# A change to a kernel

A Trainium2 kernel in raw Bass. Each change is traced through the code before it is run; then its result is given, and at the end why.

## The inputs

From the reference program:

~~~python
kernel_name = 'mk_prb_d1_jaxref_r4_b363d1'
_drawn_inputs = setup_inputs
def setup_inputs(seed: int=0):
    np.random.seed(seed)
    _w = jnp.asarray
    def _L0_attn_setup():
        import jax, jax.numpy as jnp
        import numpy as np
        BSZ, L, D, N = (2, 512, 256, 16)
        key = jax.random.key(seed)
        ks = jax.random.split(key, 6)
        x = jax.random.normal(ks[0], (BSZ, L, D), dtype=jnp.float32)
        A = -0.5 - 0.5 * jax.random.uniform(ks[1], (D, N), dtype=jnp.float32)
        s = 1.0 / np.sqrt(D)
        W_delta = jax.random.normal(ks[2], (D, D), dtype=jnp.float32) * s
        delta_bias = jnp.zeros((D,), dtype=jnp.float32)
        W_B = jax.random.normal(ks[3], (D * N, D), dtype=jnp.float32) * s
        W_C = jax.random.normal(ks[4], (D * N, D), dtype=jnp.float32) * s
        return {'x': x, 'A': A, 'W_delta': W_delta, 'delta_bias': delta_bias, 'W_B': W_B, 'W_C': W_C}
    _L0_attn_in = _L0_attn_setup()
    def _L0_ffn_setup():
        import jax, jax.numpy as jnp
        import numpy as np
        E = 8
        K = 2
        D = 256
        P = 1024
        key = jax.random.key(seed)
        ks = jax.random.split(key, 8)
        s = lambda fan_in: 1.0 / np.sqrt(fan_in)
        x = jax.random.normal(ks[0], (2, 512, D), dtype=jnp.float32)
        W1 = jax.random.normal(ks[1], (E, D, P), dtype=jnp.float32) * s(D)
        b1 = jax.random.normal(ks[2], (E, P), dtype=jnp.float32) * 0.01
        W2 = jax.random.normal(ks[3], (E, P, D), dtype=jnp.float32) * s(P)
        b2 = jax.random.normal(ks[4], (E, D), dtype=jnp.float32) * 0.01
        Wr = jax.random.normal(ks[5], (D, E), dtype=jnp.float32) * s(D)
        br = jax.random.normal(ks[6], (E,), dtype=jnp.float32) * 0.01
        return {'x': x, 'W1': W1, 'b1': b1, 'W2': W2, 'b2': b2, 'Wr': Wr, 'br': br}
    _L0_ffn_in = _L0_ffn_setup()
    _d = {'L0_attn_x': _L0_attn_in['x'], 'L0_attn_A': _L0_attn_in['A'], 'L0_attn_W_delta': _L0_attn_in['W_delta'], 'L0_attn_delta_bias': _L0_attn_in['delta_bias'], 'L0_attn_W_B': _L0_attn_in['W_B'], 'L0_attn_W_C': _L0_attn_in['W_C'], 'L0_ffn_W1': _L0_ffn_in['W1'], 'L0_ffn_b1': _L0_ffn_in['b1'], 'L0_ffn_W2': _L0_ffn_in['W2'], 'L0_ffn_b2': _L0_ffn_in['b2'], 'L0_ffn_Wr': _L0_ffn_in['Wr'], 'L0_ffn_br': _L0_ffn_in['br']}
    _x0 = _d['L0_attn_x']
    _d['L0_attn_x'] = jax.random.normal(jax.random.fold_in(jax.random.key(seed), 1), (2, 2048, 256), dtype=_x0.dtype)
    del _x0
    return _d
def setup_inputs(seed=0):
    import zlib
    import numpy as np
    out = dict(_drawn_inputs(seed))
    spreads = {'L0_attn_delta_bias': (0.0, 0.1)}
    factors = {'L0_ffn_b1': 38.052, 'L0_ffn_b2': 25.632, 'L0_ffn_br': 5.714}
    for name, (base, spread) in spreads.items():
        noise = np.random.default_rng([zlib.crc32(name.encode()), seed]).standard_normal(out[name].shape)
        drawn = base * np.exp(spread * noise) if base else spread * noise
        out[name] = jnp.asarray(drawn.astype(out[name].dtype))
    for name, factor in factors.items():
        out[name] = (out[name] * factor).astype(out[name].dtype)
    return out
~~~

## The kernel

This version passes the check below. Parts that the changes do not touch are left out, as marked.

~~~python
from contextlib import ExitStack
import concourse.bass as bass
import concourse.mybir as mybir
from concourse.alu_op_type import AluOpType as ALU
F32 = mybir.dt.float32
F16 = mybir.dt.float16
I32 = mybir.dt.int32
U32 = mybir.dt.uint32
ACT = mybir.ActivationFunctionType
AX = mybir.AxisListType
P = 128
B, L, D = 2, 2048, 256
T = B * L
N = 16
E = 8
F = 1024
KC = D // P
FC = F // P
NT = T // P
CH = 512
CT = CH // P
NCH = T // CH
RCH = L // CH
EPS = 1e-5
WSCALE = 64.0
BT = 256
BS = BT // P
NBLK = 2 * T // BT + E - 1
# ... lines 29 to 31 left out
TILES = KC * N
PIECE = 1024
NPIECE = 4
META = 4
class Chain:
    def __init__(self, eng, sem):
        self.eng, self.sem, self.n = eng, sem, 0
    def run(self, ins):
        self.n += 1
        ins.then_inc(self.sem, 1)
        self.eng.wait_ge(self.sem, self.n)
def project_z(nc, keep, out, c, done):
    for hf in range(KC):
        k = 0
        for kc in range(KC):
            for a, b in ((0, 0), (0, 1), (1, 0)):
                k += 1
                ins = nc.tensor.matmul(out[hf][:], keep["Wd"][:, a, kc, hf * P:(hf + 1) * P],
# ... lines 50 to 52 left out
def softplus_parts(nc, act, keep, src, z_ready, z_count, chain, chain_at, taken, ln_done):
    act.wait_ge(z_ready, z_count)
    for hf in range(KC):
        bias = keep["dbias"][:, hf:hf + 1]
        nc.scalar.activation(keep["zt"][:, hf], src[hf][:], ACT.Abs, scale=1.0 / WSCALE, bias=bias).then_inc(chain, 1)
        ins = nc.scalar.activation(keep["rel"][:, hf], src[hf][:], ACT.Relu, scale=1.0 / WSCALE, bias=bias)
# ... lines 59 to 64 left out
def prologue(nc, io, keep, banks, ctx):
    def sb(name, shape, dt):
        return ctx.enter_context(nc.sbuf_tensor(name, shape, dt))
    def sem(name):
        return ctx.enter_context(nc.semaphore(name))
    GN = 2
    GW = GN * D
# ... lines 72 to 132 left out
    xT = keep["xT"]
# ... lines 134 to 141 left out
    before = sb("before", [P, E], F32)
    nblk = sb("nblk", [P, E], F32)
# ... lines 144 to 149 left out
    def xt_at(part, kc, i, par, lo=0, n=CH):
# ... lines 151 to 155 left out
    block = ctx.enter_context(nc.Block())
    @block.sync
    def _(sp):
# ... lines 159 to 166 left out
        with sp.Fori(0, NG // 2) as i:
            for par in range(2):
                at = i * (2 * GW) + par * GW
# ... lines 170 to 178 left out
    def _(pool):
# ... lines 180 to 206 left out
        def c_low(i):
            for par in range(2):
                pool.wait_ge(c_hi, i * 2 + (par + 1))
                at = i * (2 * GW) + par * GW
# ... lines 211 to 221 left out
    def _(act):
# ... lines 223 to 230 left out
        def weight_group(i, par):
            at = i * (2 * GW) + par * GW
# ... lines 233 to 258 left out
    def _(dve):
        v = nc.vector
        dve.sem_inc(b_lo, 2)
        for par, kc in ((0, 1), (1, 0), (1, 1)):
# ... lines 263 to 270 left out
        ch = Chain(dve, stat_chain)
        ch.n = NT
# ... lines 273 to 292 left out
        def normalise(i):
            for par in range(2):
                dve.wait_ge(row_lo, i * 2 + (par + 1))
                for q in range(CT):
                    t = i * (2 * CT) + (par * CT + q)
                    ins = v.tensor_scalar(xcur[:, par, q, :], xall[:, bass.ds(t, 1), 0:D].rearrange("p a b -> p (a b)"),
# ... lines 299 to 301 left out
        def weights_and_copy(i, ahead):
            for par in range(2):
                at = i * (2 * GW) + par * GW
# ... lines 305 to 336 left out
        ch.run(v.tensor_tensor_scan(cs[:].rearrange("p e i -> p (e i)"), one_r[:], M[:].rearrange("p e i -> p (e i)"),
                                    0.0, ALU.mult, ALU.add))
        last = cs[:, :, NT - 1]
        ch.run(v.memset(before[:, 0:1], 0.0))
        ch.run(v.tensor_copy(before[:, 1:E], cs[:, 0:E - 1, NT - 1]))
        ch.run(v.tensor_tensor(rowc[:], last, before[:], ALU.subtract))
        dve.sem_inc(cnt_ready, 1)
        ch.run(v.tensor_tensor(cs[:], cs[:], M[:], ALU.subtract))
        dve.wait_ge(cnt_sum, 1)
        earlier, total = banks[7][:, 0:E], banks[7][:, E:2 * E]
# ... lines 347 to 352 stand in the diff
        ch.run(v.tensor_tensor(off[:], off[:], before[:], ALU.subtract))
        ch.run(v.tensor_tensor(cs[:], cs[:], off[:].unsqueeze(2).broadcast_to([P, E, NT]), ALU.add))
        for k, oh in ((0, oh1), (1, oh2)):
            ch.run(v.tensor_tensor(tmp[:], oh[:], cs[:].rearrange("p e i -> p i e"), ALU.mult))
            ch.run(v.tensor_reduce(slotf[:, k, :], tmp[:], AX.X, ALU.add))
        ch.run(v.tensor_copy(keep["slot"][:], slotf[:]))
        ch.run(v.tensor_copy(xall[:, :, D + 1], slotf[:, 0, :]))
        ch.run(v.tensor_tensor(cmpe[:], endb[:].unsqueeze(1).broadcast_to([P, NBLK, E]),
                               blk[:].unsqueeze(2).broadcast_to([P, NBLK, E]), ALU.is_le))
        ch.run(v.tensor_reduce(ebf[:], cmpe[:], AX.X, ALU.add))
# ... lines 363 to 370 left out
    def _(pe):
        mm = nc.tensor.matmul
        pe.wait_ge(consts, 3)
        pe.wait_ge(wd_lo, 2)
        with pe.Fori(0, NCH // 2) as i:
            for par in range(2):
# ... lines 377 to 379 left out
                for kc in range(KC):
                    for b in range(2):
                        for q in range(CT):
                            t = bass.ds(i * (2 * CT) + (par * CT + q), 1)
                            ins = nc.tensor.transpose(turned_parts(par, kc)[:, b, q * P:(q + 1) * P],
                                                      rows[:, t, b, kc * P:(kc + 1) * P].squeeze(1), ident16[:])
                    ins.then_inc(xt_ready, 1)
            for par in range(2):
                for done in xt_done[par]:
                    pe.wait_ge(done, i + 2)
                for q in range(CT):
                    n = 0
                    for kc in range(KC):
                        for a, b in ((0, 0), (0, 1), (1, 0), (1, 1)):
                            n += 1
                            ins = mm(banks[6][:, bass.ds(i * (2 * CT * E) + (par * CT + q) * E, E)],
                                     xt_at(a, kc, i, par, q * P, P), Wr[:, b, kc, :],
                                     start=(n == 1), stop=(n == 4 * KC))
                ins.then_inc(sc_ready, 1)
        project_z(nc, keep, banks[4:6], 0, z_ready)
        pe.wait_ge(cnt_ready, 1)
        mm(banks[7][:, 0:E], tri[:], rowc[:], start=True, stop=True)
# ... lines 402 to 427 stand in the diff
ROW_AT = {quiet(c * TILES + 21 + 16 * hf): (c, hf) for c in range(NCH) for hf in range(KC) if (c, hf) < (NCH - 1, 1)}
def turn_bank_uses():
    order = []
    for g in range(TILE_N):
        if g in ROW_AT:
# ... lines 433 to 440 stand in the diff
    for g in range(TILE_N):
        allowed = always + ([spare] if g < E0 - 2 or g >= E_END else [])
        pick = min(allowed, key=lambda k: last.get(k, -1))
        bank.append(pick)
# ... lines 445 to 469 stand in the diff
def scan_and_experts(nc, io, keep, banks, ctx):
    def sb(name, shape, dt):
# ... lines 472 to 519 stand in the diff
    B_ready = sem("B_ready")
    C_ready = sem("C_ready")
    ux_done = sem("ux_done")
    h_done = sem("h_done")
    hc_done = sem("hc_done")
    c_taken = sem("c_taken")
    state_saved = sem("state_saved")
    x32_done = sem("x32_done")
    z_chain = sem("z_chain")
    ln_done = sem("ln_done")
    delta_done = sem("delta_done")
    piece_in = [sem(f"piece_in{k}") for k in range(W_BUF)]
# ... lines 532 to 538 stand in the diff
    y_made = sem("y_made")
    y_taken = sem("y_taken")
    y_weighted = sem("y_weighted")
    w1_in = sem("w1_in")
    w2_in = sem("w2_in")
    xb_in = [sem("xb_in0"), sem("xb_in1")]
    H_done = sem("H_done")
    gelu_done = sem("gelu_done")
    hi_done = sem("hi_done")
    lo_done = sem("lo_done")
    consts_set = sem("consts_set")
    second_set = sem("second_set")
    w_moved = sem("w_moved")
# ... lines 552 to 564 stand in the diff
    def tile(g):
        return g // TILES, g % TILES // N, g % N
    def products(g):
        return g + 1 - (g // N + 1)
    def chunk_tokens(c):
        return slice(c * CT, (c + 1) * CT)
    block = ctx.enter_context(nc.Block())
# ... lines 572 to 580 stand in the diff
                fc = (pc - KC) * (FC // 2)
                sp.dma_start(wst[:, r, :].rearrange("p (c d) -> p c d", d=D),
# ... lines 583 to 597 stand in the diff
        def load_w2(b):
            ex = expert_of(sp, keep, b)
            if b >= 1:
# ... lines 601 to 606 stand in the diff
            sp.dma_start(b2[:, b % 2], io["b2"][bass.ds(ex, 1), :].broadcast_to([P, D])).then_inc(w2_in, 16)
        def load_slots(b):
            if b >= 2:
                sp.wait_ge(turn_made, USE["turn", b - 2] + 1)
                sp.wait_ge(w_set, b - 1)
                sp.wait_ge(target_set, b - 1)
            sp.dma_start(xb32[:, b % 2], xs_v[:, b]).then_inc(xb_in[b % 2], 16)
        for k in range(W_BUF):
# ... lines 615 to 641 stand in the diff
        for c in range(NCH - 1):
            if c != NCH // 2 - 1 and c != NCH - 2:
                continue
            lo, hi = (0, (c + 1) * CH) if c < NCH // 2 else (NCH // 2 * CH, (c + 1) * CH)
            sp.dma_start(io["out"].rearrange("b l d -> (b l) d")[lo:hi, :],
                         acc_rows[lo:hi, :]).then_inc(out_done, 16)
        sp.wait_ge(turn_taken, len(USE) + 1)
        sp.dma_start(io["out_tok"][:, LAST_ROWS, :], base[:]).then_inc(out_done, 16)
        sp.wait_ge(out_done, 3 * 16)
    @block.scalar
    def _(act):
# ... lines 653 to 669 left out
        def scale_piece(k):
            r = k % W_BUF
            act.wait_ge(piece_in[r], (k // W_BUF + 1) * 16)
            nc.scalar.activation(wst[:, r, :], wst[:, r, :], ACT.Copy, scale=WSCALE).then_inc(p_scaled, 1)
        def high_piece(k):
            if k >= HL_BUF:
                act.wait_ge(piece_out[k % HL_BUF], k // HL_BUF * 16)
            act.wait_ge(p_scaled, k + 1)
            nc.scalar.activation(whl[:, k % HL_BUF, 0, :], wst[:, k % W_BUF, :], ACT.Copy).then_inc(p_hi, 1)
        def take_z(c, hf):
            part = (c - 1) * KC + hf
            if part >= 1:
                act.wait_ge(delta_done, part)
            act.wait_ge(turn_made, USE["z", c, hf] + 1)
            bias = keep["dbias"][:, hf:hf + 1]
            nc.scalar.activation(zt[:], Tps[:], ACT.Abs, scale=1.0 / WSCALE, bias=bias).then_inc(z_chain, 1)
            nc.scalar.activation(rel[:], Tps[:], ACT.Relu, scale=1.0 / WSCALE, bias=bias).then_inc(turn_taken, 1)
            act.wait_ge(z_chain, part * 2 + 1)
# ... lines 688 to 699 stand in the diff
                act.wait_ge(lo_done, (b - 1) * 2 + q + 1)
            for fc in range(q * (FC // 2), (q + 1) * (FC // 2)):
                if fc % 2 == 0:
                    act.wait_ge(H_done, b * PAIRS + fc // 2 + 1)
                nc.scalar.activation(h32[:, fc, :], Hps[fc // 2 % 2][:, fc % 2 * BT:(fc % 2 + 1) * BT],
                                     ACT.Gelu_apprx_tanh, bias=b1[:, b % 2, fc:fc + 1],
                                     scale=1.0 / WSCALE).then_inc(gelu_done, 1)
        def high_h(b, q):
            act.wait_ge(gelu_done, b * FC + (q + 1) * (FC // 2))
# ... lines 709 to 757 stand in the diff
            nc.gpsimd.tensor_tensor(dcur[:, hf], rel[:], zt[:], ALU.add).then_inc(delta_done, 1)
# ... lines 759 to 765 stand in the diff
                out=io["xs"], out_offset=bass.IndirectOffsetOnAxis(keep["slot"][:, k, i:i + 1], 0),
                in_=xrows[:, i], in_offset=None).then_inc(scattered, 16)
# ... lines 768 to 787 stand in the diff
                pool.wait_ge(acc_set, 16)
            else:
                pool.wait_ge(added, ADD["row", c] * 16)
            nc.gpsimd.dma_start(acc_tok[:, chunk_tokens(c), :], base[:], accum_op=ALU.add).then_inc(added, 16)
        nc.gpsimd.iota(own[:], pattern=[[P, BS]], base=0, channel_multiplier=1,
# ... lines 793 to 828 stand in the diff
        def ux_op(g):
            bank = banks[b_bank[g]][:]
            dve.wait_ge(ax_done, g + 1)
            dve.wait_ge(B_ready, g + 1)
            v.tensor_tensor(bank, ax[:, g % MR], bank, ALU.mult).then_inc(ux_done, 1)
        def scan_op(g):
            c, s = divmod(g, TILES)
            dve.wait_ge(ux_done, g + 1)
            first = c % RCH == 0
            saved = (c // RCH * (RCH - 1) + c % RCH - 1) * TILES + s + 1
            if g >= HR:
                cp = (g - HR) // TILES
                if cp % RCH != RCH - 1:
                    dve.wait_ge(state_saved, (cp // RCH * (RCH - 1) + cp % RCH) * TILES + (g - HR) % TILES + 1)
            if not first:
                dve.wait_ge(state_saved, saved)
            v.tensor_tensor_scan(hb[:, g % HR], aexp[:, g % AR], banks[b_bank[g]][:],
                                 0.0 if first else state[:, s:s + 1], ALU.mult, ALU.add).then_inc(h_done, 1)
        def hc_op(g):
# ... lines 848 to 851 left out
            if n == 0 and c >= 1:
                dve.wait_ge(turn_made, USE["row", c - 1, hf] + 1)
            dst, done = (ysum[:, hf], c_taken) if n == 0 else (bank, hc_done)
            v.scalar_tensor_tensor(dst, hb[:, g % HR], keep["rA"][:, hf, n:n + 1], bank, ALU.mult,
                                   ALU.mult).then_inc(done, 1)
        def acc_op(g):
            c, hf, n = tile(g)
            if n == 0:
                return
# ... lines 861 to 903 stand in the diff
                dve.wait_ge(added, (ADD["row", c - 1] + 1) * 16)
            v.tensor_scalar(base[:, :, hf * P:(hf + 1) * P], Tps[:].rearrange("p (q d) -> p q d", q=CT),
                            1.0 / (WSCALE * WSCALE), None, ALU.mult).then_inc(turn_taken, 1)
        def last_rows(hf, bank):
            dst = base[:, :, hf * P:(hf + 1) * P]
            v.scalar_tensor_tensor(dst, bank[:].rearrange("p (q d) -> p q d", q=CT), 1.0 / (WSCALE * WSCALE), dst,
# ... lines 910 to 930 stand in the diff
        dve.wait_ge(turn_made, USE["row", NCH - 1, 0] + 1)
        last_rows(0, Tps)
        dve.wait_ge(y_made, NBLK + 1)
        last_rows(1, Yps)
    @block.tensor
    def _(pe):
        mm = nc.tensor.matmul
        def project(bank, W, g, done):
            c, hf, n = tile(g)
            k = 0
            for kc in range(KC):
                for a, b in ((0, 0), (0, 1), (1, 0)):
                    k += 1
                    ins = mm(bank[:], W[:, a, kc, n, hf * P:(hf + 1) * P], xT[:, c, b, kc, :],
# ... lines 945 to 961 left out
        def turn(b):
            pe.wait_ge(xb_in[b % 2], (b // 2 + 1) * 16)
            turn_free(("turn", b))
            for a in range(2):
                for kc in range(KC):
                    for s in range(BS):
                        at = (a * KC + kc) * BS + s
                        ins = nc.tensor.transpose(Tps[:].bitcast(F16)[:, at * P:(at + 1) * P],
                                                  xb[:, b % 2, s, (a * KC + kc) * P:(a * KC + kc + 1) * P],
                                                  keep["ident16"][:])
            ins.then_inc(turn_made, 1)
        def hidden(b, q):
            if q == 0:
                pe.wait_ge(turn_taken, USE["turn", b] + 1)
                pe.wait_ge(w1_in, (b + 1) * 32)
                if b == 0:
                    pe.wait_ge(h_done, max(g for g in range(E0) if b_bank[g] == 4) + 1)
                    pe.wait_ge(c_taken, max(g for g in range(E0) if c_bank[g] == 5) + 1)
            for fc in range(q * (FC // 2), (q + 1) * (FC // 2)):
                if fc % 2 == 0 and (b or q):
                    pe.wait_ge(gelu_done, b * FC + fc - 2)
                k = 0
                for kc in range(KC):
# ... lines 985 to 991 stand in the diff
            if part == 0:
                pe.wait_ge(w2_in, (b + 1) * 32)
# ... lines 994 to 1002 stand in the diff
                ins.then_inc(y_made, 1)
        def project_z(c, hf):
            turn_free(("z", c, hf))
            k = 0
            for kc in range(KC):
                for a, b in ((0, 0), (0, 1), (1, 0)):
                    k += 1
                    ins = mm(Tps[:], keep["Wd"][:, a, kc, hf * P:(hf + 1) * P], xT[:, c, b, kc, :],
                             start=(k == 1), stop=(k == 3 * KC))
            ins.then_inc(turn_made, 1)
        def turn_rows(c, hf, bank, done):
            pe.wait_ge(c_taken, c * TILES + (hf + 1) * N)
            for q in range(CT):
                ins = nc.tensor.transpose(bank[:, q * P:(q + 1) * P], ysum[:, hf, q * P:(q + 1) * P], keep["ident"][:])
            ins.then_inc(done, 1)
        project_b(0)
        for g in range(TILE_N):
# ... lines 1020 to 1042 stand in the diff
    with ExitStack() as ctx:
        keep = {}
        def kp(name, shape, dt):
            keep[name] = ctx.enter_context(nc.sbuf_tensor(f"k_{name}", shape, dt))
        kp("WB", [P, 2, KC, N, D], F16)
        kp("WC", [P, 2, KC, N, D], F16)
        kp("xT", [P, NCH, 2, KC, CH], F16)
        kp("Wd", [P, 2, KC, D], F16)
        kp("dcur", [P, KC, CH], F32)
        kp("A", [P, KC, N], F32)
# ... lines 1053 to 1062 left out
        keep["zeros_out"] = ctx.enter_context(nc.semaphore("zeros_out"))
        banks = [ctx.enter_context(nc.psum_tensor(f"bank{i}", [P, 512], F32)) for i in range(8)]
# ... lines 1065 to 1068 left out
def kernel(**inputs):
# ... lines 1070 to 1089 left out
    io = {k: nc.dram_tensor(f"in_{k}", v.shape, mybir.dt.from_np(v.dtype), kind="ExternalInput").ap()
          for k, v in arrays.items()}
    io["out"] = nc.dram_tensor("out", (B, L, D), F32, kind="ExternalOutput").ap()
# ... lines 1093 to 1095 left out
~~~

## The check

Each version is built for the chip and then run in the instruction-level simulator with its race detector on. The run must end, and the outputs must be finite and agree with the reference within bounds. A version can fail by a data race, a semaphore race, a deadlock, NaN or inf, wrong values, a read of memory that it has not written, or a refusal by the build. The simulator fills memory that was never written with NaN and refuses most reads of bytes that still belong to an earlier tile. The race detector takes semaphore waits and drains, with what follows from them, as order. Queue order serves between TensorE's matmuls and transposes, except in the row-tile case below; on another engine it does not order a compute instruction's write after an earlier compute instruction's read, whatever the distance. It also counts as data races, when nothing orders them, two engines on one PSUM bank and 32-partition quadrant, reads included; two matmuls from different row tiles of one tiling mode into one bank and quadrant; and two Pool instructions in which different Q7 cores both read or both write the same 16 partitions, the cores being counted from each operand's start partition. A wait on an engine's compute instruction covers its earlier compute instructions. Most reads of SBUF or PSUM bytes last written under another tensor's name are refused, padding included.

## Change 1, to the kernel above

~~~diff
--- before.py
+++ after.py
@@ -347,6 +347,7 @@
         ch.run(v.tensor_tensor(cmpb[:], total.unsqueeze(2).broadcast_to([P, E, MAXB]),
                                thr[:].unsqueeze(1).broadcast_to([P, E, MAXB]), ALU.is_gt))
         ch.run(v.tensor_reduce(nblk[:], cmpb[:], AX.X, ALU.add))
+        ch.run(v.tensor_scalar(nblk[:], nblk[:], 1.0, None, ALU.max))
         ch.run(v.tensor_tensor_scan(endb[:], one_r[:, 0:E], nblk[:], 0.0, ALU.mult, ALU.add))
         ch.run(v.tensor_tensor(off[:], endb[:], nblk[:], ALU.subtract))
         ch.run(v.scalar_tensor_tensor(off[:], off[:], float(BT), earlier, ALU.mult, ALU.add))
@@ -402,26 +403,23 @@
         mm(banks[7][:, E:2 * E], ones[:], rowc[:], start=True, stop=True).then_inc(cnt_sum, 1)
 TILE_N = NCH * TILES
 SPLITS = E * NPIECE
-E0 = 45
-STEP = 5
-E_END = E0 + STEP * NBLK
+E0 = 36
+EARLY, LONG, STEP = E, 6, 5
 PAIRS = FC // 2
 DOWN = [(s, fc) for s in range(BS) for fc in range(FC)]
-DOWN_AT = (0, 6, 11, 16)
-W_BUF, HL_BUF = 4, 2
-def block_at(g, shift):
-    b, r = divmod(g - E0 - shift, STEP)
-    return b if r == 0 and 0 <= b < NBLK else None
-def turn_block(g):
-    return 0 if g == E0 - 2 else block_at(g, 3 - STEP) if g >= E0 else None
-def down_part(g):
-    for k in range(3):
-        b = block_at(g, STEP + 2 + k)
-        if b is not None:
-            return b, k
-    return None
+DOWN_CUT = (0, 6, 11, 16)
+W_BUF = HL_BUF = 2
+def block_start(b):
+    return E0 + LONG * min(b, EARLY) + STEP * max(b - EARLY, 0)
+E_END = block_start(NBLK)
+HIDDEN_AT = {block_start(b) + q: (b, q) for b in range(NBLK) for q in range(2)}
+DOWN_AT = {block_start(b + 1) + 2 + k + (b + 1 < EARLY): (b, k) for b in range(NBLK) for k in range(3)}
+TURN_AT = {block_start(b) - 2: b for b in range(NBLK)}
+TAKE_Y_AT = {block_start(b + 1) + 5 + (b + 1 < EARLY): b for b in range(NBLK)}
+SLOT_AT = {block_start(b) + 4: b for b in range(NBLK)}
+SLOT_DATA_AT = {block_start(b) + 5 + (b < EARLY): b for b in range(NBLK)}
 def quiet(g):
-    while E0 - 2 <= g < E_END and (g - E0) % STEP > 1:
+    while any(k in TURN_AT for k in (g - 1, g, g + 1)):
         g += 1
     return g
 Z_AT = {quiet(c * TILES + 13 + 15 * hf): (c + 1, hf) for c in range(NCH - 1) for hf in range(KC)}
@@ -433,8 +431,8 @@
             order.append(("row",) + ROW_AT[g])
         if g in Z_AT:
             order.append(("z",) + Z_AT[g])
-        if turn_block(g) is not None:
-            order.append(("turn", turn_block(g)))
+        if g in TURN_AT:
+            order.append(("turn", TURN_AT[g]))
     return {name: i for i, name in enumerate(order)}
 def tile_banks(always, spare):
     last, bank, before = {}, [], []
@@ -445,25 +443,30 @@
         before.append(last.get(pick))
         last[pick] = g
     return bank, before
-def piece_step(k):
-    return k * 5 // 4
-def scatter_step(j):
-    return j * 5 // 8
+def split_order():
+    order = [(0, 0), (0, 1), (1, 0), (1, 1)]
+    for e in range(E):
+        order += [(e, 2), (e, 3)]
+        if e + 2 < E:
+            order += [(e + 2, 0), (e + 2, 1)]
+    return order
+PIECES = split_order()
+PIECE_AT = {k: E0 - 18 + 4 * k if k < 4 else block_start((k - 4) // 4) + 3 + k % 4 for k in range(SPLITS)}
+def pieces_before(expert, last_part):
+    n = PIECES.index((expert, last_part)) + 1
+    return [(n + HL_BUF - 1 - r) // HL_BUF for r in range(HL_BUF)]
 def row_add_step(c):
     return (c + 1) * TILES + (20 if c == 0 else 14)
-def block_add_step(b):
-    return E0 + STEP * b + 13
 def adds_before():
     count, n = {}, 0
-    for g in range(TILE_N):
+    for g in range(TILE_N + 8):
         for c in range(NCH - 1):
             if row_add_step(c) == g:
                 count["row", c] = n
                 n += 1
-        for b in range(NBLK):
-            if block_add_step(b) == g:
-                count["block", b] = n
-                n += BS
+        if g - 3 in TAKE_Y_AT:
+            count["block", TAKE_Y_AT[g - 3]] = n
+            n += BS
     return count, n
 def expert_of(eng, keep, b):
     return eng.value_load(keep["eblk"][0:1, b:b + 1], min_val=0, max_val=E - 1)
@@ -472,48 +475,44 @@
         return ctx.enter_context(nc.sbuf_tensor(name, shape, dt))
     def sem(name):
         return ctx.enter_context(nc.semaphore(name))
-    AR, MR, HR = 6, 4, 3
+    AR, MR, HR = 5, 4, 3
     LEAD = AR - 1
     aexp = sb("aexp", [P, AR, CH], F32)
     ax = sb("ax", [P, MR, CH], F32)
     hb = sb("hb", [P, HR, CH], F32)
-    x32 = sb("x32", [P, KC, CH], F32)
+    x32 = sb("x32", [P, CH], F32)
     ysum = sb("ysum", [P, KC, CH], F32)
     rel = sb("rel", [P, CH], F32)
     zt = sb("zt", [P, CH], F32)
     state = sb("state", [P, TILES], F32)
     base = sb("base", [P, CT, D], F32)
-    stage = sb("stage", [P, (W_BUF + HL_BUF) * PIECE], F32)
+    wst = sb("wst", [P, W_BUF, PIECE], F32)
+    whl = sb("whl", [P, HL_BUF, 2, PIECE], F16)
+    xb32 = sb("xb", [P, 2, BS, D + META], F32)
+    xb = xb32[:].bitcast(F16)
+    xbt = sb("xbt", [P, 2, KC, BT], F16)
     b1 = sb("b1", [P, 2, FC], F32)
+    b2 = sb("b2", [P, 2, D], F32)
+    yo = sb("yo", [P, BS, D], F32)
+    hs1_low = sb("hs1_low", [P, FC, BT], F16)
     own = sb("own", [P, BS], F32)
     trash = sb("trash", [P, BS], F32)
-    second = sb("second", [P, 2, BS], F32)
-    wslot = sb("wslot", [P, 2, BS], F32)
-    empty = sb("empty", [P, 2, BS], F32)
-    target = sb("target", [P, 2, BS], U32)
+    second = sb("second", [P, BS], F32)
+    wslot = sb("wslot", [P, BS], F32)
+    empty = sb("empty", [P, BS], F32)
+    target = sb("target", [P, BS], U32)
     Hps, Yps, Tps = banks[4:6], banks[6], banks[7]
     b_bank, b_before = tile_banks([0, 1], 4)
     c_bank, c_before = tile_banks([2, 3], 5)
     xT, WB, WC, A = keep["xT"], keep["WB"], keep["WC"], keep["A"]
     dcur, xrows = keep["dcur"], keep["x"]
-    wst = stage[:, 0:W_BUF * PIECE].rearrange("p (r f) -> p r f", r=W_BUF)
-    whl = stage[:, W_BUF * PIECE:(W_BUF + HL_BUF) * PIECE].bitcast(F16).rearrange("p (r h f) -> p r h f", r=HL_BUF, h=2)
-    XW = D + META
-    xb32 = stage[:, 0:2 * BS * XW].rearrange("p (r s d) -> p r s d", r=2, s=BS)
-    xb = stage[:, 0:2 * BS * XW].bitcast(F16).rearrange("p (r s d) -> p r s d", r=2, s=BS)
-    at = 2 * BS * XW
-    xbt = stage[:, at:at + PIECE].bitcast(F16).rearrange("p (r a c s) -> p r a c s", r=2, a=2, c=KC)
-    at += PIECE
-    b2 = stage[:, at:at + 2 * D].rearrange("p (r d) -> p r d", r=2)
-    at += 2 * D
-    yo = stage[:, at:at + PIECE].rearrange("p (r s d) -> p r s d", r=2, s=BS)
-    at += PIECE
     xflat = xrows[:].rearrange("p t d -> p (t d)")
     w1 = xflat[:, 0:2048].bitcast(F16).rearrange("p (c h f) -> p c h f", c=KC, h=2)
     w2 = xflat[:, 2048:4096].bitcast(F16).rearrange("p (c h f d) -> p c h f d", c=2, h=2, f=FC // 2)
     h32 = xflat[:, 4096:6144].rearrange("p (f s) -> p f s", f=FC)
-    hs = [xflat[:, 6144:8192].bitcast(F16).rearrange("p (a f s) -> p a f s", a=2, f=FC),
-          stage[:, at:at + 2 * PIECE].bitcast(F16).rearrange("p (a f s) -> p a f s", a=2, f=FC)]
+    hs0 = xflat[:, 6144:8192].bitcast(F16).rearrange("p (a f s) -> p a f s", a=2, f=FC)
+    hs = [[hs0[:, a] for a in range(2)],
+          [xT[:, 0].rearrange("p a c t -> p (a c t)").rearrange("p (f s) -> p f s", f=FC), hs1_low[:]]]
     a_ready = sem("a_ready")
     em1_done = sem("em1_done")
     ax_done = sem("ax_done")
@@ -532,7 +531,7 @@
     piece_out = [sem(f"piece_out{k}") for k in range(HL_BUF)]
     p_scaled = sem("p_scaled")
     p_hi = sem("p_hi")
-    p_lo = [sem("p_lo_pool"), sem("p_lo_dve")]
+    p_lo = sem("p_lo")
     scattered = sem("scattered")
     turn_made = sem("turn_made")
     turn_taken = sem("turn_taken")
@@ -552,13 +551,14 @@
     w_set = sem("w_set")
     empty_set = sem("empty_set")
     target_set = sem("target_set")
+    row_found = sem("row_found")
     acc_set = sem("acc_set")
     added = sem("added")
     base_in = sem("base_in")
     out_done = sem("out_done")
     USE = turn_bank_uses()
     ADD, ADDS = adds_before()
-    acc_rows = io["acc"][0:T, :]
+    acc_rows = io["acc"][1:T + 1, :]
     acc_tok = acc_rows.rearrange("(i p) d -> p i d", p=P)
     xs_v = io["xs"].rearrange("(b s p) d -> p b s d", s=BS, p=P)
     LAST_ROWS = slice((NCH - 1) * CT, NCH * CT)
@@ -572,9 +572,9 @@
     @block.sync
     def _(sp):
         def load_piece(k):
-            ex, pc, r = k // NPIECE, k % NPIECE, k % W_BUF
+            (ex, pc), r = PIECES[k], k % W_BUF
             if k >= W_BUF:
-                sp.wait_ge(p_lo[k % 2], (k - W_BUF) // 2 + 1)
+                sp.wait_ge(p_lo, k - W_BUF + 1)
             if pc < KC:
                 sp.dma_start(wst[:, r, :], io["W1"][ex, pc * P:(pc + 1) * P, :]).then_inc(piece_in[r], 16)
             else:
@@ -583,15 +583,21 @@
                              io["W2"][ex, fc * P:(fc + FC // 2) * P, :].rearrange("(c p) d -> p c d", p=P))\
                     .then_inc(piece_in[r], 16)
         def store_piece(k):
-            sp.wait_ge(p_lo[k % 2], k // 2 + 1)
-            sp.dma_start(io["wsplit"][k // NPIECE, :, k % NPIECE, :, :].rearrange("p h f -> p (h f)"),
+            ex, pc = PIECES[k]
+            sp.wait_ge(p_lo, k + 1)
+            sp.dma_start(io["wsplit"][ex, :, pc, :, :].rearrange("p h f -> p (h f)"),
                          whl[:, k % HL_BUF].rearrange("p h f -> p (h f)")).then_inc(piece_out[k % HL_BUF], 16)
+        def split_stored(expert, last_part):
+            for r, n in enumerate(pieces_before(expert, last_part)):
+                sp.wait_ge(piece_out[r], n * 16)
         def load_w1(b):
             ex = expert_of(sp, keep, b)
             if b >= 1:
                 sp.wait_ge(H_done, b * PAIRS)
             if b >= 2:
                 sp.wait_ge(gelu_done, (b - 1) * FC)
+            if b < E:
+                split_stored(b, KC - 1)
             sp.dma_start(w1, io["wsplit"][bass.ds(ex, 1), :, 0:KC].rearrange("a p c h f -> p (a c) h f"))\
                 .then_inc(w1_in, 16)
             sp.dma_start(b1[:, b % 2], io["b1"][bass.ds(ex, 1)].rearrange("a p c -> p (a c)")).then_inc(w1_in, 16)
@@ -601,6 +607,8 @@
                 sp.wait_ge(y_made, b)
             if b >= 2:
                 sp.wait_ge(y_taken, b - 1)
+            if b < E:
+                split_stored(b, NPIECE - 1)
             sp.dma_start(w2.rearrange("p c h f d -> p c h (f d)"),
                          io["wsplit"][bass.ds(ex, 1), :, KC:NPIECE].rearrange("a p c h f -> p (a c) h f"))\
                 .then_inc(w2_in, 16)
@@ -615,27 +623,27 @@
             load_piece(k)
         for g in range(TILE_N):
             for k in range(SPLITS):
-                if piece_step(k) + 4 == g:
+                if PIECE_AT[k] + 2 == g:
                     store_piece(k)
                     if k + W_BUF < SPLITS:
                         load_piece(k + W_BUF)
-            if g == E0 - 3:
-                sp.dma_start(acc_rows, io["x"].rearrange("b l d -> (b l) d")).then_inc(acc_set, 16)
-                for r in range(HL_BUF):
-                    sp.wait_ge(piece_out[r], SPLITS // HL_BUF * 16)
+            if g == E0 - 4:
                 sp.wait_ge(scattered, 2 * NT * 16)
                 load_slots(0)
                 load_slots(1)
                 load_w1(0)
+            if g == E0 + 2:
+                sp.dma_start(acc_rows, io["x"].rearrange("b l d -> (b l) d")).then_inc(acc_set, 16)
+            b, q = HIDDEN_AT.get(g - 1, (NBLK, 0))
+            if q == 1 and b + 1 < NBLK:
+                load_w1(b + 1)
+            b, k = DOWN_AT.get(g - 1, (NBLK, 0))
+            if k == 2 and b + 1 < NBLK:
+                load_w2(b + 1)
+            if g == block_start(1) + 1:
                 load_w2(0)
-            b = block_at(g, 2)
-            if b is not None and b + 1 < NBLK:
-                load_w1(b + 1)
-            b = block_at(g, 2 * STEP)
-            if b is not None and b + 1 < NBLK:
-                load_w2(b + 1)
-            b = block_at(g, STEP)
-            if b is not None and b + 2 < NBLK:
+            b = SLOT_DATA_AT.get(g - 2, NBLK)
+            if b + 2 < NBLK:
                 load_slots(b + 2)
         sp.wait_ge(added, ADDS * 16)
         sp.dma_start(base[:], acc_tok[:, LAST_ROWS, :]).then_inc(base_in, 16)
@@ -688,12 +696,6 @@
             nc.scalar.activation(zt[:], zt[:], ACT.Exp, scale=-1.0).then_inc(z_chain, 1)
             act.wait_ge(z_chain, part * 2 + 2)
             nc.scalar.activation(zt[:], zt[:], ACT.Ln, bias=1.0).then_inc(ln_done, 1)
-        def take_x(b):
-            act.wait_ge(turn_made, USE["turn", b] + 1)
-            if b >= 2:
-                act.wait_ge(H_done, (b - 1) * PAIRS)
-            nc.scalar.activation(xbt[:, b % 2].rearrange("p a c s -> p (a c s)"), Tps[:].bitcast(F16),
-                                 ACT.Copy).then_inc(turn_taken, 1)
         def gelus(b, q):
             act.wait_ge(w1_in, (b + 1) * 32)
             if b >= 1:
@@ -709,49 +711,44 @@
             if b >= 2:
                 act.wait_ge(y_made, b - 1)
             fs = slice(q * (FC // 2), (q + 1) * (FC // 2))
-            nc.scalar.activation(hs[b % 2][:, 0, fs, :], h32[:, fs, :], ACT.Copy).then_inc(hi_done, 1)
+            nc.scalar.activation(hs[b % 2][0][:, fs, :], h32[:, fs, :], ACT.Copy).then_inc(hi_done, 1)
         for g in range(LEAD):
             exp_tile(g)
         for g in range(MR - 1):
             less_one(g)
         for g in range(TILE_N):
-            first, late = block_at(g, 1), block_at(g, 2)
-            if first is not None:
-                gelus(first, 0)
-                high_h(first, 0)
-            if late is not None:
-                gelus(late, 1)
-                high_h(late, 1)
-                if g - 1 + LEAD < TILE_N:
+            b, q = HIDDEN_AT.get(g - 1, (None, None))
+            if b is not None:
+                gelus(b, q)
+                high_h(b, q)
+                if q == 1 and g - 1 + LEAD < TILE_N:
                     exp_tile(g - 1 + LEAD)
+            for k in range(SPLITS):
+                if PIECE_AT[k] == g:
+                    scale_piece(k)
             if g >= 1 and (g - 1) // TILES % RCH != RCH - 1:
                 save_state(g - 1)
-            if g >= 1 and g - 1 in Z_AT:
+            if g - 1 in Z_AT:
                 take_z(*Z_AT[g - 1])
-            if g >= 1 and turn_block(g - 1) is not None:
-                take_x(turn_block(g - 1))
-            if first is None and g + LEAD < TILE_N:
+            if q != 0 and g + LEAD < TILE_N:
                 exp_tile(g + LEAD)
             if g + MR - 1 < TILE_N:
                 less_one(g + MR - 1)
             for k in range(SPLITS):
-                if piece_step(k) + 2 == g:
+                if PIECE_AT[k] == g:
                     high_piece(k)
-            for k in range(SPLITS):
-                if piece_step(k) + 1 == g:
-                    scale_piece(k)
     @block.gpsimd
     def _(pool):
         def restore_x(c, hf):
             if c or hf:
-                pool.wait_ge(ax_done, c * TILES + hf * N - N if c == 0 else (c - 1) * TILES + hf * N + N)
-            nc.gpsimd.tensor_tensor(x32[:, hf], xT[:, c, 0, hf], xT[:, c, 1, hf], ALU.add).then_inc(x32_done, 1)
+                pool.wait_ge(ax_done, c * TILES + hf * N)
+            nc.gpsimd.tensor_tensor(x32[:], xT[:, c, 0, hf], xT[:, c, 1, hf], ALU.add).then_inc(x32_done, 1)
         def times_x(g):
             c, hf, n = tile(g)
             pool.wait_ge(em1_done, g + 1)
             if n == 0:
                 pool.wait_ge(x32_done, c * KC + hf + 1)
-            nc.gpsimd.tensor_tensor(ax[:, g % MR], ax[:, g % MR], x32[:, hf], ALU.mult).then_inc(ax_done, 1)
+            nc.gpsimd.tensor_tensor(ax[:, g % MR], ax[:, g % MR], x32[:], ALU.mult).then_inc(ax_done, 1)
         def add_delta(c, hf):
             pool.wait_ge(a_ready, (c - 1) * TILES + hf * N + N)
             pool.wait_ge(ln_done, (c - 1) * KC + hf + 1)
@@ -759,7 +756,7 @@
         def low_piece(k):
             pool.wait_ge(p_hi, k + 1)
             nc.gpsimd.tensor_tensor(whl[:, k % HL_BUF, 1, :], wst[:, k % W_BUF, :], whl[:, k % HL_BUF, 0, :],
-                                    ALU.subtract).then_inc(p_lo[0], 1)
+                                    ALU.subtract).then_inc(p_lo, 1)
         def scatter(j):
             i, k = j // 2, j % 2
             nc.gpsimd.indirect_dma_start(
@@ -768,20 +765,33 @@
         def low_h(b, q):
             fs = slice(q * (FC // 2), (q + 1) * (FC // 2))
             pool.wait_ge(hi_done, b * 2 + q + 1)
-            nc.gpsimd.tensor_tensor(hs[b % 2][:, 1, fs, :], h32[:, fs, :], hs[b % 2][:, 0, fs, :],
+            nc.gpsimd.tensor_tensor(hs[b % 2][1][:, fs, :], h32[:, fs, :], hs[b % 2][0][:, fs, :],
                                     ALU.subtract).then_inc(lo_done, 1)
+        def slot_data(b):
+            token, _, w0, dw = (xb32[:, b % 2, :, D + m] for m in range(META))
+            tt = nc.gpsimd.tensor_tensor
+            pool.wait_ge(second_set, b + 1)
+            tt(second[:], second[:], dw, ALU.mult).then_inc(w_moved, 1)
+            pool.wait_ge(empty_set, b + 1)
+            tt(empty[:], empty[:], token, ALU.add).then_inc(row_found, 1)
+            pool.wait_ge(w_moved, b + 1)
+            tt(wslot[:], second[:], w0, ALU.add).then_inc(w_set, 1)
+            pool.wait_ge(row_found, b + 1)
+            if b >= 1:
+                pool.wait_ge(added, (ADD["block", b - 1] + BS) * 16)
+            nc.gpsimd.tensor_copy(target[:], empty[:]).then_inc(target_set, 1)
         def add_block(b):
             pool.wait_ge(y_taken, b + 1)
             pool.wait_ge(w_set, b + 1)
-            nc.gpsimd.tensor_tensor(yo[:, b % 2], yo[:, b % 2], wslot[:, b % 2].unsqueeze(2).broadcast_to([P, BS, D]),
+            nc.gpsimd.tensor_tensor(yo[:], yo[:], wslot[:].unsqueeze(2).broadcast_to([P, BS, D]),
                                     ALU.mult).then_inc(y_weighted, 1)
             pool.wait_ge(y_weighted, b + 1)
             pool.wait_ge(target_set, b + 1)
             pool.wait_ge(added, ADD["block", b] * 16)
             for s in range(BS):
                 nc.gpsimd.indirect_dma_start(
-                    out=io["acc"], out_offset=bass.IndirectOffsetOnAxis(target[:, b % 2, s:s + 1], 0),
-                    in_=yo[:, b % 2, s], in_offset=None, compute_op=ALU.add).then_inc(added, 16)
+                    out=io["acc"], out_offset=bass.IndirectOffsetOnAxis(target[:, s:s + 1], 0),
+                    in_=yo[:, s], in_offset=None, compute_op=ALU.add).then_inc(added, 16)
         def add_rows(c):
             pool.wait_ge(turn_taken, USE["row", c, KC - 1] + 1)
             if c == 0:
@@ -793,36 +803,33 @@
                        allow_small_or_imprecise_dtypes=True)
         nc.gpsimd.iota(trash[:], pattern=[[P, BS]], base=T + 1, channel_multiplier=1,
                        allow_small_or_imprecise_dtypes=True).then_inc(consts_set, 1)
-        restore_x(0, 0)
         for g in range(TILE_N):
             c, s = divmod(g, TILES)
+            if s % N == 0:
+                restore_x(c, s // N)
             times_x(g)
             if s == 4 and c >= 1:
                 add_delta(c, 1)
-            if s == 5:
-                restore_x(c, 1)
             if s == 22 and c + 1 < NCH:
                 add_delta(c + 1, 0)
-            if s == 23 and c + 1 < NCH:
-                restore_x(c + 1, 0)
             if g == 0:
                 pool.wait_ge(keep["zeros_out"], 16)
-            for k in range(0, SPLITS, 2):
-                if piece_step(k) + 4 == g:
+            for k in range(SPLITS):
+                if PIECE_AT[k] + 3 == g:
                     low_piece(k)
-            for j in range(2 * NT):
-                if scatter_step(j) == g:
-                    scatter(j)
-            for q in range(2):
-                b = block_at(g, 4 + q)
-                if b is not None:
-                    low_h(b, q)
+            if g < NT:
+                scatter(2 * g)
+                scatter(2 * g + 1)
+            b, q = HIDDEN_AT.get(g - 4, (None, None))
+            if b is not None:
+                low_h(b, q)
             for c in range(NCH - 1):
                 if row_add_step(c) == g:
                     add_rows(c)
-            for b in range(NBLK):
-                if block_add_step(b) == g:
-                    add_block(b)
+            if g - 3 in TAKE_Y_AT:
+                add_block(TAKE_Y_AT[g - 3])
+            if g - 3 in SLOT_DATA_AT:
+                slot_data(SLOT_DATA_AT[g - 3])
     @block.vector
     def _(dve):
         v = nc.vector
@@ -861,43 +868,29 @@
             dve.wait_ge(hc_done, products(g))
             dve.wait_ge(c_taken, g)
             v.tensor_tensor(ysum[:, hf], ysum[:, hf], banks[c_bank[g]][:], ALU.add).then_inc(c_taken, 1)
-        def low_piece(k):
-            dve.wait_ge(p_hi, k + 1)
-            v.tensor_tensor(whl[:, k % HL_BUF, 1, :], wst[:, k % W_BUF, :], whl[:, k % HL_BUF, 0, :],
-                            ALU.subtract).then_inc(p_lo[1], 1)
+        def slot_marks(b):
+            token, slot0 = xb32[:, b % 2, :, D], xb32[:, b % 2, :, D + 1]
+            dve.wait_ge(xb_in[b % 2], (b // 2 + 1) * 16)
+            if b == 0:
+                dve.wait_ge(consts_set, 1)
+            else:
+                dve.wait_ge(w_set, b)
+                dve.wait_ge(target_set, b)
+            v.scalar_tensor_tensor(second[:], slot0, -float(b * BT), own[:], ALU.add,
+                                   ALU.not_equal).then_inc(second_set, 1)
+            v.scalar_tensor_tensor(empty[:], token, 0.0, trash[:], ALU.is_equal, ALU.mult).then_inc(empty_set, 1)
+        def take_x(b):
+            dve.wait_ge(turn_made, USE["turn", b] + 1)
+            if b >= 1:
+                dve.wait_ge(H_done, b * PAIRS)
+            v.tensor_copy(xbt[:].rearrange("p a c s -> p (a c s)"), Tps[:].bitcast(F16)).then_inc(turn_taken, 1)
         def take_y(b):
             dve.wait_ge(y_made, b + 1)
-            if b >= 2:
-                dve.wait_ge(added, (ADD["block", b - 2] + BS) * 16)
-            v.scalar_tensor_tensor(yo[:, b % 2], Yps[:].rearrange("p (s d) -> p s d", d=D), 1.0 / WSCALE,
+            if b >= 1:
+                dve.wait_ge(added, (ADD["block", b - 1] + BS) * 16)
+            v.scalar_tensor_tensor(yo[:], Yps[:].rearrange("p (s d) -> p s d", d=D), 1.0 / WSCALE,
                                    b2[:, b % 2].unsqueeze(1).broadcast_to([P, BS, D]), ALU.mult,
                                    ALU.add).then_inc(y_taken, 1)
-        def slot_op(b, k):
-            r = b % 2
-            token, slot0, w0, dw = (xb32[:, r, :, D + m] for m in range(META))
-            if k == 0:
-                dve.wait_ge(xb_in[r], (b // 2 + 1) * 16)
-                if b == 0:
-                    dve.wait_ge(consts_set, 1)
-                v.scalar_tensor_tensor(second[:, r], slot0, -float(b * BT), own[:], ALU.add,
-                                       ALU.not_equal).then_inc(second_set, 1)
-            if k == 1:
-                dve.wait_ge(second_set, b + 1)
-                v.tensor_tensor(second[:, r], second[:, r], dw, ALU.mult).then_inc(w_moved, 1)
-            if k == 2:
-                dve.wait_ge(w_moved, b + 1)
-                if b >= 2:
-                    dve.wait_ge(y_weighted, b - 1)
-                v.tensor_tensor(wslot[:, r], second[:, r], w0, ALU.add).then_inc(w_set, 1)
-            if k == 3:
-                v.scalar_tensor_tensor(empty[:, r], token, 0.0, trash[:], ALU.is_equal,
-                                       ALU.mult).then_inc(empty_set, 1)
-            if k == 4:
-                dve.wait_ge(empty_set, b + 1)
-                if b >= 2:
-                    dve.wait_ge(added, (ADD["block", b - 2] + BS) * 16)
-                v.scalar_tensor_tensor(target[:, r], empty[:, r], -1.0, token, ALU.add,
-                                       ALU.add).then_inc(target_set, 1)
         def take_rows(c, hf):
             dve.wait_ge(turn_made, USE["row", c, hf] + 1)
             if hf == 0 and c >= 1:
@@ -910,21 +903,19 @@
                                    ALU.mult, ALU.add).then_inc(turn_taken, 1)
         ux_op(0)
         for g in range(TILE_N):
-            if block_at(g, 2 * STEP) is not None:
-                take_y(block_at(g, 2 * STEP))
-            if g >= 1 and g - 1 in ROW_AT and ROW_AT[g - 1][0] < NCH - 1:
+            if g - 1 in TURN_AT:
+                take_x(TURN_AT[g - 1])
+            if g in SLOT_AT:
+                slot_marks(SLOT_AT[g])
+            if g in TAKE_Y_AT:
+                take_y(TAKE_Y_AT[g])
+            if g - 1 in ROW_AT and ROW_AT[g - 1][0] < NCH - 1:
                 take_rows(*ROW_AT[g - 1])
             if g + 1 < TILE_N:
                 ux_op(g + 1)
-            for k in range(STEP):
-                if block_at(g, k) is not None:
-                    slot_op(block_at(g, k), k)
             scan_op(g)
             if g >= 1:
                 acc_op(g - 1)
-            for k in range(1, SPLITS, 2):
-                if piece_step(k) + 3 == g:
-                    low_piece(k)
             hc_op(g)
         acc_op(TILE_N - 1)
         dve.wait_ge(base_in, 16)
@@ -985,7 +976,7 @@
                     for a, c in ((0, 0), (0, 1), (1, 0)):
                         k += 1
                         ins = mm(Hps[fc // 2 % 2][:, fc % 2 * BT:(fc % 2 + 1) * BT], w1[:, kc, a, fc * P:(fc + 1) * P],
-                                 xbt[:, b % 2, c, kc, :], start=(k == 1), stop=(k == 3 * KC))
+                                 xbt[:, c, kc, :], start=(k == 1), stop=(k == 3 * KC))
                 if fc % 2 == 1:
                     ins.then_inc(H_done, 1)
         def down(b, part):
@@ -994,9 +985,9 @@
                 pe.wait_ge(lo_done, b * 2 + 2)
                 if b >= 1:
                     pe.wait_ge(y_taken, b)
-            for s, fc in DOWN[DOWN_AT[part]:DOWN_AT[part + 1]]:
+            for s, fc in DOWN[DOWN_CUT[part]:DOWN_CUT[part + 1]]:
                 for k, (a, c) in enumerate(((0, 0), (0, 1), (1, 0))):
-                    ins = mm(Yps[:, s * D:(s + 1) * D], hs[b % 2][:, a, fc, s * P:(s + 1) * P],
+                    ins = mm(Yps[:, s * D:(s + 1) * D], hs[b % 2][a][:, fc, s * P:(s + 1) * P],
                              w2[:, fc // (FC // 2), c, fc % (FC // 2), :], start=(fc == 0 and k == 0),
                              stop=(fc == FC - 1 and k == 2))
             if part == 2:
@@ -1020,23 +1011,22 @@
             if g + 1 < TILE_N:
                 project_b(g + 1)
             project_c(g)
-            for q in range(2):
-                if block_at(g, q) is not None:
-                    hidden(block_at(g, q), q)
-            if down_part(g) is not None:
-                down(*down_part(g))
+            if g in HIDDEN_AT:
+                hidden(*HIDDEN_AT[g])
+            if g in DOWN_AT:
+                down(*DOWN_AT[g])
             if g in ROW_AT:
                 turn_free(("row",) + ROW_AT[g])
                 turn_rows(*ROW_AT[g], Tps, turn_made)
             if g in Z_AT:
                 project_z(*Z_AT[g])
-            if turn_block(g) is not None:
-                turn(turn_block(g))
+            if g in TURN_AT:
+                turn(TURN_AT[g])
         pe.wait_ge(y_taken, NBLK)
         turn_rows(NCH - 1, 1, Yps, y_made)
 def program(nc, io):
     io["xs"] = nc.dram_tensor("xs", [NSLOT, D + META], F32).ap()
-    io["acc"] = nc.dram_tensor("acc", [T + BT, D], F32).ap()
+    io["acc"] = nc.dram_tensor("acc", [T + 1 + BT, D], F32).ap()
     io["wsplit"] = nc.dram_tensor("wsplit", [E, P, NPIECE, 2, PIECE], F16).ap()
     io["x_tok"] = io["x"].rearrange("b (i p) d -> p (b i) d", p=P)
     io["out_tok"] = io["out"].rearrange("b (i p) d -> p (b i) d", p=P)
~~~

### Trace

1. Hunks, in order.
 - Prologue: `nblk` is clamped to at least 1.
 - Schedule: E0 becomes 36; tables replace `block_at`; W_BUF becomes 2.
 - `turn_bank_uses`: the turn entries come from TURN_AT.
 - `split_order`, PIECE_AT and `pieces_before` are new; `adds_before` takes its block steps from TAKE_Y_AT + 3.
 - Buffers: AR 5; `x32`, `xbt`, `yo`, `second`, `wslot`, `empty`, `target` become single; `stage` is split into named tensors; `hs[1][0]` lies in `xT[:, 0]`.
 - Semaphores: one `p_lo`; new `row_found`; `acc_rows` is `acc[1:T+1]`.
 - Sync: piece order, `split_stored`, and the accumulator fill at E0+2.
 - Act: `take_x` leaves. Pool: all low pieces, `slot_data`, `add_block`. DVE: `slot_marks`, `take_x`, `take_y`. PE: indices.
 - `acc` gains a row.

2. Clamp. Can the block count pass NBLK = 39? Counts sum to 8192. With all eight experts used, the ceilings sum to at most 32+7 = 39, and an empty expert costs 1, no more than its remainder would. It fits. Every expert then owns a block, so block b uses an expert no greater than b.

3. Weight pieces. PIECES starts (0,0),(0,1),(1,0),(1,1),(0,2),(0,3),(2,0),(2,1). PIECE_AT gives 18, 22, 26, 30, 39, 40, 41, 42, 45. Stores are at +2.
 - `load_w1(0)` at 32 needs pieces 0 and 1, stored at 20 and 24.
 - `load_w1(1)` at 38 needs piece 3, stored at 32.
 - `load_w2(0)` at 43 needs piece 5, stored at 42.
 - In the middle, `load_w1(b+1)` at start(b)+2 needs piece 4b+3, placed at start(b-1)+6 = start(b) and stored at start(b)+2. The store loop stands first in that step.
 - Last, `load_w2(7)` at start(7)+6 needs piece 31, stored at start(6)+8 = start(7)+2.
 `pieces_before` counts each parity: n=6 gives 3 and 3. For b >= 8 everything was waited for already.

4. Do two piece buffers deadlock? `scale_piece(6)` at Act 41 needs `load_piece(6)`, issued at Sync 41 after `p_lo` reaches 5. That is Pool step 42, which needs `less_one(42)`, issued by Act at step 39. The cycle does not form. The reload waits for `p_lo` k+1, after the last reader of that `wst` slot, and `high_piece` waits for `piece_out`.

5. `hs[1][0]` has 2*2*512 = 2048 fp16, equal to 8*256. Chunk 0 of `xT` is read by projections through g=31 and by `restore_x(0, ...)`. Its first overwrite is `high_h(1,0)` at Act 43, behind `gelu_done` and so `H_done` from PE step 42. PE's earlier projections are covered; the Pool reads reach it through `ax_done`, `ux_done`, `h_done` and PE's bank waits. No early overwrite appears. Later blocks wait for `y_made`.

6. Single buffers. `take_x(b)` waits for `H_done` b*PAIRS before overwriting `xbt`. `take_y(b)` waits for `added` through block b-1 before overwriting `yo`. `slot_marks(b)` waits for `w_set` and `target_set` of b before touching `second` and `empty`. In `slot_data(b)`, `wslot` is rewritten in the step of `add_block(b-1)`, after that call's own `y_weighted` wait; `target` waits for `added`. `restore_x` waits for `ax_done` c*32+hf*16, so every earlier use of `x32` has ended. Those overwrites have their waits.

7. Spaces. Against 24,576 bytes of `stage`, the new tensors take 8192+8192+4160+2048+2048+2048+4096 = 30,784; AR and `x32` give back 4096. The growth is about 2 KiB; the total cannot be formed because part of the kept list is left out. New Pool operands are all in SBUF, and `target` stays U32.

8. Accumulator rows. `empty + token` is the token index plus one, or T+1 to T+256 for an empty slot. `acc` has T+257 rows, so no address is out of bounds. Whether the padding rows are cleared stands in lines left out.

9. Order of the adds. TAKE_Y_AT for block 0 is start(1)+5+1 = 48, so Pool calls `add_block(0)` at g = 51. `row_add_step(0)` is 32+20 = 52. Hence ADD["block",0] = 0 and ADD["row",0] = 2: the block add now comes first. The old step was 45+13 = 58, behind the row add.

10. `add_rows(0)` waits for `acc_set`, not `added`. Can it overlap `add_block(0)`? At g = 51, SLOT_DATA_AT for block 1 is 42+6 = 48, so `slot_data(1)` follows `add_block(0)` in the same step and waits for `added` (0+2)*16 = 32. Pool cannot reach step 52 before both block DMAs have landed. That pair is ordered, and so are the increments that meet the 32.

11. Does `add_block(0)` wait for the accumulator's contents? Sync at g = 38 issues `sp.dma_start(acc_rows, ...).then_inc(acc_set, 16)`, a write of all 4096 rows, 4 MiB. `add_block(0)` waits for `y_taken`, `w_set`, `y_weighted`, `target_set` and `added` >= 0, which is always met. The only printed wait on `acc_set` is in `add_rows(0)`, one step later. Formerly it preceded every block add on Pool.

12. Could another chain carry that completion? `y_made` of block 0 rests on `w1_in` and `w2_in`, raised by other Sync DMAs, some issued after the fill. The Trainium skill's DMA page states that completion is not FIFO per issuing engine, and that a later DMA's semaphore says nothing certain about an earlier one. No printed line has Sync or another engine wait for `acc_set`. The block add reads and writes rows of `acc` that the fill writes, so nothing orders the two; the page on accumulating DMAs warns that a write landing in between is lost.

13. Weighing: the slot reuse, weight stores and bank uses close. What stands is the unordered fill of `acc` against the two indirect accumulates of block 0, present on every schedule since the wait is missing. Wrong values could follow on a slow fill, but the race detector should meet the DRAM access pair first. The forecast is a data race, with doubt over how the detector treats DMAs of one queue.

Verdict before the run: it fails with a data race (chance of passing: 25 in 100).

### Result

The version passed the check. It also gave the right result on a Trainium2 chip.

## Why change 1 passed

A near version deadlocked:

~~~text
DeadlockException: Deadlock detected!
simulate(): machine quiescent with 14 timeline(s) still parked — deadlock:
  Core 0: SP waits for an instruction of its own.
  The program has branches, so an instruction said to be still to come may never run.
  Core 0: SP is stuck at I-20285 (FusedRegOps, just before kernel.py:601): piece_out1 (Sem157) is 48 and must be >= 64. SP I-1690 (DMACopy, kernel.py:588) would add 16, but comes 6 instructions after this wait, on the same engine; 12 more instructions would add to it.
  Core 0: PE is stuck at I-1272
~~~

From that version to this one:

~~~diff
--- before.py
+++ after.py
@@ -623,4 +623,9 @@
             load_piece(k)
         for g in range(TILE_N):
+            for k in range(SPLITS):
+                if PIECE_AT[k] + 2 == g:
+                    store_piece(k)
+                    if k + W_BUF < SPLITS:
+                        load_piece(k + W_BUF)
             if g == E0 - 4:
                 sp.wait_ge(scattered, 2 * NT * 16)
@@ -641,9 +646,4 @@
             if b + 2 < NBLK:
                 load_slots(b + 2)
-            for k in range(SPLITS):
-                if PIECE_AT[k] + 2 == g:
-                    store_piece(k)
-                    if k + W_BUF < SPLITS:
-                        load_piece(k + W_BUF)
         sp.wait_ge(added, ADDS * 16)
         sp.dma_start(base[:], acc_tok[:, LAST_ROWS, :]).then_inc(base_in, 16)
~~~

The placement that could most easily break is on the Sync queue. `load_w1` now waits through `split_stored` for stores that Sync itself issues. For `load_w1(2)`, `pieces_before(2, 1)` gives n = 8, so both `piece_out` semaphores must reach 4 * 16 = 64. The eighth piece, k = 7, has PIECE_AT 36 + 3 + 3 = 42, so its store falls in step 44. `HIDDEN_AT` holds (1, 1) at 43, so `load_w1(2)` falls in step 44 too. The store loop stands first in the step, and that position keeps it right.

The near version had the loop last. Its message fits: `piece_out1` is 48, from pieces 1, 3 and 5, and must be 64. The missing increment comes from a store 6 instructions later on the same engine. The deciding rule comes from the code and the message: an engine's wait cannot be met by an instruction behind it on that engine.

The accumulator fill is likely ordered by a chain. Sync issues it at step 38 and `load_w2(0)` at 43. `down(0, 0)` waits for `w2_in` 32, and `y_made` and `y_taken` lead on to `add_block(0)`. By the DMA page, each semaphore write lands after that SDMA engine's earlier writes. Both transfers likely use all 16 engines (4096 rows; 128 partitions). No run isolates this.

The trace in hindsight. Step 12 went wrong. It named `w2_in` and dismissed it because "completion is not FIFO per issuing engine". The page's example of that is a later DMA on one engine, which says nothing about an earlier one's other 15. The same passage says the increment is a strongly ordered write, landing after every earlier write of its SDMA engine. The step assumed the exception applied and never worked out how many engines each transfer uses. `acc_rows` has 4096 rows and `w2` has 128 partitions, both divisible by 16, and `pe.wait_ge(w2_in, (b + 1) * 32)` asks for the full counts of the `w2` and `b2` loads. The check's text also says that a wait on an engine's compute instruction covers its earlier compute instructions.

Step 11's statement that `add_block(0)` has no direct `acc_set` wait is true, but it lists `y_taken` without following it back to the fill; step 13 then calls the fill unordered. Step 3 was right, and its remark that the store loop stands first is exactly what the near version lost.

To carry over. When an engine gains a wait on DMAs that it issues itself, compare the step and the position within the step of the wait and of the last store it counts. Before calling two DMAs unordered, follow later waits back and count the SDMA engines each transfer uses.
